# A change to a kernel

A Trainium2 kernel in Tile. Each change is traced through the code before it is run; then its result is given, and at the end why.

## The inputs

From the reference program:

~~~python
kernel_name = 'mk_recurrent_d1_jaxref_r8_570c44'
def setup_inputs(seed: int=0):
    np.random.seed(seed)
    _w = jnp.asarray
    def _L0_attn_setup():
        import jax, jax.numpy as jnp
        import numpy as np
        BLOCK_H = 32
        BLOCK_W = 32
        N_FEAT = 512
        K_FEAT = 512
        key = jax.random.key(seed)
        k1, k2, k3 = jax.random.split(key, 3)
        data = jax.random.normal(k1, (4, 128, K_FEAT), dtype=jnp.float32)
        weight = jax.random.normal(k2, (N_FEAT, K_FEAT), dtype=jnp.float32) * 0.02
        nb, kb = (N_FEAT // BLOCK_H, K_FEAT // BLOCK_W)
        block_pattern = jax.random.randint(k3, (nb, kb), 0, 2, dtype=jnp.int32)
        mask = jnp.repeat(jnp.repeat(block_pattern, BLOCK_H, axis=0), BLOCK_W, axis=1)
        return {'data': data, 'weight': weight, 'mask': mask}
    _L0_attn_in = _L0_attn_setup()
    def _L0_ffn_setup():
        import jax, jax.numpy as jnp
        import numpy as np
        RMS_EPS = 1e-05
        key = jax.random.key(seed)
        k1, k2, k3, k4 = jax.random.split(key, 4)
        B, S, H, I = (1, 256, 512, 1792)
        x = jax.random.normal(k1, (B, S, H), dtype=jnp.float32)
        ln_w = jnp.ones((H,), dtype=jnp.float32)
        gate_w = jax.random.normal(k2, (I, H), dtype=jnp.float32) * 0.02
        up_w = jax.random.normal(k3, (I, H), dtype=jnp.float32) * 0.02
        down_w = jax.random.normal(k4, (H, I), dtype=jnp.float32) * 0.02
        return {'x': x, 'ln_w': ln_w, 'gate_w': gate_w, 'up_w': up_w, 'down_w': down_w}
    _L0_ffn_in = _L0_ffn_setup()
    _d = {'L0_attn_data': _L0_attn_in['data'], 'L0_attn_weight': _L0_attn_in['weight'], 'L0_attn_mask': _L0_attn_in['mask'], 'L0_ffn_ln_w': _L0_ffn_in['ln_w'], 'L0_ffn_gate_w': _L0_ffn_in['gate_w'], 'L0_ffn_up_w': _L0_ffn_in['up_w'], 'L0_ffn_down_w': _L0_ffn_in['down_w']}
    _x0 = _d['L0_attn_data']
    _d['L0_attn_data'] = jax.random.normal(jax.random.fold_in(jax.random.key(seed), 1), (2, 1024, 512), dtype=_x0.dtype)
    del _x0
    return _d
~~~

## The kernel

This version passes the check below. Parts that the changes do not touch are left out, as marked.

~~~python
from contextlib import ExitStack
import concourse.bass as bass
import concourse.tile as tile
from concourse import mybir
from concourse.masks import make_identity
from concourse._compat import with_exitstack
F32 = mybir.dt.float32
I32 = mybir.dt.int32
AF = mybir.ActivationFunctionType
ALU = mybir.AluOpType
AX = mybir.AxisListType
P = 128
W = 512
BLK = 32
EPS = 1e-5
OUTER = (1, 2, 6, 5, 7, 3, 4)
@with_exitstack
def tile_masked_linear_gated_ffn(
    ctx: ExitStack,
    tc: tile.TileContext,
    x: bass.AP,
    x_t: bass.AP,
# ... lines 23 to 28 left out
):
    nc = tc.nc
    NT, H = x.shape
    KC = H // P
    G = gu.shape[0]
    NTT = NT // W
    TT = W // P
# ... lines 36 to 40 left out
    acc_dram = tc.dram_tile([G + 1, P, 4, W], F32, name="acc_dram")
    dw_dram = tc.dram_tile([4, P, G, 256], F32, name="dw_dram")
    const = ctx.enter_context(tc.tile_pool(name="const", bufs=1))
    small = ctx.enter_context(tc.tile_pool(name="small", bufs=2))
    big = ctx.enter_context(tc.tile_pool(name="big", bufs=1))
    ps = ctx.enter_context(tc.tile_pool(name="ps", bufs=1, space=bass.MemoryType.PSUM))
    HD = {1: 0, 2: 1, 3: 2, 5: 3, 6: 4, 7: 5, 4: 6}
    events = []
    EARLY = {}
    def at(pos, fn, *args):
        events.append((pos, len(events), fn, args))
    RINGS = (("B1", 7), ("B2", 7), ("B6", 7), ("B5", 7), ("B7", 7), ("B3", 7), ("B4", 7),
             ("acc", 8), ("v5", 9), ("vc", 4), ("s5", 2), ("s2", 2),
             ("a1", 6), ("free", 3), ("q", 5), ("s", 4), ("c1", 4), ("tmp", 6))
    mem = big.tile([P, sum(n for _, n in RINGS), W], F32, tag="mem", name="mem")
# ... lines 56 to 59 left out
    F = first_slot
    def slot(tag, name=None):
        i, n = ring[tag]
        ring[tag][0] += 1
        return mem[:, first_slot[tag] + i % n, :]
    def slots(i, n):
        return mem[:, i : i + n, :]
    PSB = {"X": 3, "Y": 2, "Z": 1, "V": 2}
    def bank(tag, name):
        return ps.tile([P, W], F32, tag=tag, name=name, bufs=PSB[tag])
    def add(eng, o, a, b, op=ALU.add):
        eng.tensor_tensor(o, a, b, op)
    dve, pool, act = nc.vector, nc.gpsimd, nc.scalar
    lnw_sb = const.tile([P, KC], F32, tag="lnw", name="lnw_sb")
    ident = const.tile([P, P], F32, tag="ident", name="ident")
    blockones = const.tile([P, P], F32, tag="blockones", name="blockones")
    keep = const.tile([P, 4, 16], F32, tag="keep", name="keep")
    ones = const.tile([P, 1], F32, tag="ones", name="ones")
    def constants():
        make_identity(nc, ident)
        nc.gpsimd.memset(ones, 1.0)
        nc.gpsimd.memset(blockones, 0.0)
        for b in range(P // BLK):
            nc.gpsimd.memset(blockones[b * BLK : (b + 1) * BLK, b * BLK : (b + 1) * BLK], 1.0)
    xt, raw, stat = {}, {}, {}
    fac = small.tile([P, 2, 2, TT], F32, tag="fac", name="fac", bufs=1)
    agg = small.tile([P, NTT, TT, 2], F32, tag="agg", name="agg", bufs=1)
    rms = small.tile([P, NTT, TT], F32, tag="rms", name="rms", bufs=1)
    def load_x(t):
        for i in range(TT):
            xt[t, i] = mem[:, (F["B6"], F["B3"] + 2, F["v5"], F["B4"])[t] + i, :]
            nc.sync.dma_start(xt[t, i], x[(t * TT + i) * P : (t * TT + i + 1) * P, :])
    def stats(t, i):
        st = small.tile([P, 6], F32, tag="st", name=f"st_{t}_{i}")
        nc.vector.bn_stats(st, xt[t, i])
        nc.vector.bn_aggr(agg[:, t, i, :], st)
    def factors(t):
        if t < 2:
            scl, nb = fac[:, 0, t, :], fac[:, 1, t, :]
        else:
            scl = small.tile([P, TT], F32, tag="scl", name=f"scl_{t}")
            nb = small.tile([P, TT], F32, tag="nb", name=f"nb_{t}")
        stat[t] = (scl, nb)
        def last():
            nc.vector.reciprocal(scl, scl)
            nc.vector.scalar_tensor_tensor(nb, agg[:, t, :, 0], -1.0, scl, ALU.mult, ALU.mult)
        return [lambda: nc.vector.tensor_scalar(scl, agg[:, t, :, 1], 1.0 + EPS, EPS * EPS, ALU.mult, ALU.add),
                lambda: nc.scalar.activation(scl, scl, AF.Sqrt), last]
    def normalise(t, i, eng, cols=slice(0, W)):
        scl, nb = stat[t]
        v = xt[t, i][:, cols]
        if eng is not act:
            eng.tensor_scalar(v, v, scl[:, i : i + 1], nb[:, i : i + 1], ALU.mult, ALU.add)
            return
        nc.scalar.activation(v, v, AF.Identity, bias=nb[:, i : i + 1], scale=scl[:, i : i + 1])
    pt = {}
    def transpose(t, c, i, tag):
        if (t, c) not in pt:
            pt[t, c] = bank(tag, f"pt_{t}_{c}")
        nc.tensor.transpose(pt[t, c][:, i * P : (i + 1) * P], xt[t, i][:, c * P : (c + 1) * P], ident)
    def evacuate(t, c, eng):
        K, k, Hh, n = c // 2, c % 2, t // 2, t % 2
        tag = {(0, 0): "B1", (1, 0): "B2", (1, 1): "B3"}[K, Hh]
        r = slot("tmp" if (k, n) == (0, 1) else tag, f"raw_{c}_{t}")
        if eng is act:
            nc.scalar.copy(r, pt[t, c])
        else:
            nc.vector.tensor_copy(r, pt[t, c])
        raw[c, t] = r
    def rms_factor():
        def first():
            nc.vector.tensor_scalar_add(rms, agg[:, :, :, 1], EPS)
            nc.vector.reciprocal(rms, rms)
            nc.vector.tensor_mul(rms, agg[:, :, :, 1], rms)
            nc.vector.tensor_scalar_add(rms, rms, EPS)
        return [first, lambda: nc.scalar.activation(rms, rms, AF.Sqrt)]
    def rms_store():
        b = bank("V", "rms_rows")
        nc.tensor.transpose(b[: NTT * TT, :P], rms.rearrange("p t i -> p (t i)"), ident)
        rows = small.tile([NTT * TT, P], F32, tag="rms_rows", name="rms_rows", bufs=1)
        nc.vector.tensor_copy(rows, b[: NTT * TT, :P])
        nc.sync.dma_start(rms_dram.rearrange("(i p) -> i p", p=P), rows)
    rms_bc = {}
    def rms_rows(t):
        rms_bc[t] = mem[:, F["a1"] + t, :]
        nc.sync.dma_start(rms_bc[t], rms_dram[t * W : (t + 1) * W].unsqueeze(0).to_broadcast([P, W]))
    bblk, bop = {}, {}
    def outer_b(q, k, n, eng):
        B = lambda K, H_: pt[2 + n, k] if (K, H_) == (0, 1) else raw[2 * K + k, 2 * H_ + n]
# ... lines 149 to 159 left out
        bblk[q, k, n] = o
    def inner_b(q, m, eng):
        b11, b12, b21, b22 = (bblk.get((q, k, n)) for k in (0, 1) for n in (0, 1))
        if q in (1, 2):
# ... lines 164 to 176 left out
        bop[q, m] = o
    def operand(q, m):
        if m in (1, 2, 3):
            k, n = {1: (0, 0), 2: (1, 0), 3: (1, 1)}[m]
            if q in (1, 2, 3):
                K, Hh = {1: (0, 0), 2: (1, 0), 3: (1, 1)}[q]
                return raw[2 * K + k, 2 * Hh + n]
            return bblk[q, k, n]
        return bop[q, m]
    BLOCKS = (6, 5, 7, 3, 4)
    aq, aop, wblk = {}, {}, {}
    def w_slots(g):
        return (F["s"], F["s"] + 5) if g % 2 else (F["q"], F["a1"] + 4)
    def load_a(g, K):
        aq[g, 0, K] = mem[:, F["a1"] + 2 * (g % 3) + K, :]
        nc.sync.dma_start(aq[g, 0, K], gu[g, 0, K] if g < G else wm[0, K])
    def scaled(o, a, g, K, eng=act):
        if g == G:
            if o is not a:
                nc.scalar.copy(o, a)
            return
        for c in range(2):
            cols, w = slice(c * 256, (c + 1) * 256), lnw_sb[:, 2 * K + c : 2 * K + c + 1]
            if eng is pool:
                nc.gpsimd.tensor_scalar(o[:, cols], a[:, cols], w, None, ALU.mult)
            else:
                nc.scalar.mul(o[:, cols], a[:, cols], w)
    def scale_a(g, K, eng=act):
        scaled(aq[g, 0, K], aq[g, 0, K], g, K, eng)
    def load_block(g):
        i, _ = w_slots(g)
        wblk[g] = [mem[:, i + k, :] for k in range(5)]
        for k, (R, K) in ((1, (1, 0)), (4, (1, 1)), (0, (0, 0)), (3, (0, 1))):
            nc.sync.dma_start(wblk[g][k], gu[g, R, K] if g < G else wm[R, K])
    def outer_a(g):
        b = wblk[g]
        v = {}
        def in_bank(k, K):
            v[k] = bank("V", f"a{k}_{g}")
            scaled(v[k], b[k], g, K)
        return [lambda: scaled(b[2], b[1], g, 0), lambda: scaled(b[4], b[4], g, 1), lambda: in_bank(1, 0),
                lambda: in_bank(0, 0), lambda: add(dve, b[1], v[1], b[4]),
                lambda: add(dve, b[2], v[0], b[2], ALU.subtract), lambda: add(dve, b[0], b[1], v[0], ALU.subtract),
                lambda: in_bank(3, 1), lambda: add(dve, b[3], v[3], b[0], ALU.subtract)]
    mrows = {}
    def load_mask(R, K):
        mrows[R, K] = mem[:, F["q"] + 2 * R + K, :].bitcast(I32)
        nc.sync.dma_start(mrows[R, K], mask[R, K])
    mask_sums = small.tile([P, 4, 16], F32, tag="mask_sums", name="mask_sums", bufs=1)
    def mask_rows(R, K):
        nc.vector.tensor_reduce(mask_sums[:, 2 * R + K, :], mrows[R, K].rearrange("p (b j) -> p b j", j=BLK), AX.X, ALU.add)
    def mask_blocks():
        pm = bank("V", "pm")
        nc.tensor.matmul(pm[:, :64], blockones, mask_sums.rearrange("p a b -> p (a b)"), start=True, stop=True)
        nc.vector.tensor_scalar(keep.rearrange("p a b -> p (a b)"), pm[:, :64], 0.0, None, ALU.is_gt)
    def mask_a(v, R, K):
        v = v.rearrange("p (b j) -> p b j", j=BLK)
        k = keep[:, 2 * R + K, :].unsqueeze(2).to_broadcast([P, 16, BLK])
        nc.gpsimd.tensor_tensor(v, v, k, ALU.mult)
    def inner_a(g, part, k0=0, n=2):
        if part == 1:
            i, si, qs = F["a1"] + 2 * (g % 3), F["s"] + 2 * (g % 2), (1, 2)
        else:
            i, si, qs = *w_slots(g), BLOCKS
        a, s = slots(i + k0, n), slots(si + k0, n)
        a11, a21, a12, a22 = (a[:, :, k * P : (k + 1) * P] for k in range(4))
        s1, s2, s3, s4 = (s[:, :, k * P : (k + 1) * P] for k in range(4))
        for k in range(n):
            aop[g, qs[k0 + k]] = {1: a11[:, k], 2: a12[:, k], 3: s4[:, k], 4: a22[:, k],
                                  5: s1[:, k], 6: s2[:, k], 7: s3[:, k]}
        return [lambda: add(pool, s1, a21, a22), lambda: add(pool, s2, s1, a11, ALU.subtract),
                lambda: add(pool, s4, a12, s2, ALU.subtract), lambda: add(pool, s3, a11, a21, ALU.subtract)]
    rop = {}
    R1 = F["B6"] + 4
    RQ = ([F["B5"] + 1 + k for k in range(6)] + [F["B3"], F["B3"] + 6], [F["B7"] + k for k in range(7)] + [F["B3"] + 1])
    def raw_x(q, k, n, eng=nc.sync):
        o = rop[q, k, n] = mem[:, RQ[q - 1][2 * k + n], :]
        c = 2 * (q - 1) + k
        eng.dma_start(o, x_t[c * P : (c + 1) * P, n * W : (n + 1) * W])
    def raw_t(q, m, eng):
        b11, b12, b21, b22 = (rop[q, k, n] for k in (0, 1) for n in (0, 1))
        o = rop[q, m] = mem[:, RQ[q - 1][{5: 4, 6: 5, 7: 6, 4: 7}[m]], :]
        a, b = {5: lambda: (b12, b11), 6: lambda: (b22, rop[q, 5]), 7: lambda: (b22, b12),
                4: lambda: (b21, rop[q, 6])}[m]()
        add(eng, o, a, b, ALU.subtract)
    def raw_operand(q, m):
        return rop[(q,) + {1: (0, 0), 2: (1, 0), 3: (1, 1)}[m]] if m < 4 else rop[q, m]
    row_sums = small.tile([P, 2, 2], F32, tag="row_sums", name="row_sums", bufs=1)
    def sum_rows(rs, K):
        for r in range(2):
            for c in range(2):
                nc.tensor.matmul(rs[:, 2 * K + r : 2 * K + r + 1], aq[0, 0, K][:, (2 * c + r) * P :][:, :P], ones,
                                 start=c == 0, stop=c == 1, skip_group_check=True)
    def fac_store():
        b = bank("V", "fac_rows")
        nc.tensor.transpose(b[: 4 * TT, :P], fac.rearrange("p a t i -> p (a t i)"), ident)
        rows = small.tile([4 * TT, P], F32, tag="fac_rows", name="fac_rows", bufs=1)
        nc.scalar.copy(rows, b[: 4 * TT, :P])
        nc.sync.dma_start(fac_dram.rearrange("a t (i p) -> (a t i) p", p=P), rows)
        for a in range(2):
            for t in range(2):
                nc.sync.dma_start(fac_bc(a, t), fac_dram[a, t].unsqueeze(0).to_broadcast([P, W]))
    def fac_bc(a, t):
        return mem[:, F["v5"] + 4 + 2 * a + t, :]
    def weights(g, q, m):
        if q < 3 and m in (1, 2, 4):
            return aq[g, 0, q - 1][:, {1: 0, 2: 2, 4: 3}[m] * P :][:, :P]
        return aop[g, q][m]
    def instance(j, g, q, prior, dest, after):
        st = {}
        seeded = j not in (0, 2, 3)
        def mm(m, tag, key, first):
            if first and key not in st:
                st[key] = bank("Y" if key == "z" and j == 3 else tag, f"{key}_{j}")
            nc.tensor.matmul(st[key], weights(g, q, m), (raw_operand if j < 2 else operand)(q, m), start=first and not (key == "z" and seeded),
                             stop=True, skip_group_check=True)
        def seed():
            if seeded:
                st["z"] = bank("Z", f"z_{j}")
                nc.scalar.copy(st["z"], st["x"])
            else:
                st["s1"] = slot("s2" if j == 3 else "s5", f"s1_{j}")
                if prior is None:
                    nc.scalar.copy(st["s1"], st["x"])
                else:
                    add(dve, st["s1"], st["x"], prior(0))
        def snap(key, name, i):
            s = st[name] = slot(name, f"{name}_{j}")
            if prior is None:
                nc.scalar.copy(s, st[key])
            else:
                add(dve, s, st[key], prior(i))
        def total(key, name, i):
            if key == "z" and not seeded:
                name = "s1"
            if name:
                add(dve, dest(i), st[key], st[name])
            elif prior is None:
                nc.scalar.copy(dest(i), st[key])
            else:
                add(dve, dest(i), st[key], prior(i))
        at(EARLY.get((j, 0), EARLY.get((j, 1), 7 * j) + 1), seed)
        for off, m, tag, first, snapshot, out in (
            (0, 1, "X", True, None, None),
            (2, 5, "Y", True, ("s5", 3), None),
            (3, 2, "Z", True, None, (None, 0)),
            (4, 6, "X", False, ("s2", 1), None),
            (6, 3, "Y", False, None, ("s2", 1)),
            (8, 7, "X", False, None, ("s5", 3)),
            (12, 4, "X", False, None, (None, 2)),
        ):
            key, pos = tag.lower(), 7 * j + off
            at(EARLY.get((j, m), pos), mm, m, tag, key, first)
            if j < 2:
                pos = EARLY[j, m]
            if snapshot:
                at(EARLY.get((j, key), pos + 1), snap, key, *snapshot)
            elif out:
                pos += 2.3 if prior is None and m == 2 and seeded else 1
                pos = EARLY.get((j, "z" if m == 2 else ("out", m)), pos)
                at(pos, total, key, *out)
                after(out[1], pos)
    def raw_results(p1, c11, silu, h_out):
        tmp = [mem[:, F["B7"] + k, :] for k in range(7)] + [mem[:, F["B5"] + 1, :]]
        def shift(K, i):
            r, n = divmod(i, 2)
            nc.scalar.mul(tmp[4 * K + i], fac_bc(1, n), row_sums[:, K, r : r + 1])
        pos = 22.0
        for n in (0, 1):
            for i in (n, n + 2):
                at(pos - 0.1, shift, 0, i)
                at(pos, lambda i=i, n=n: add(pool, p1(i), p1(i), fac_bc(0, n), ALU.mult))
                at(pos + 1.5, lambda i=i: add(pool, p1(i), p1(i), tmp[i]))
                at(pos + 2.9, shift, 1, i)
                at(pos + 3, lambda i=i, n=n: add(pool, c11(i), c11(i), fac_bc(0, n), ALU.mult))
                at(pos + 4.5, lambda i=i: add(pool, c11(i), c11(i), tmp[4 + i]))
                at(pos + 6, lambda i=i: add(pool, c11(i), c11(i), p1(i)))
                pos += 7.5
            at(pos + 0.2, *silu(n))
            at(pos + 1.5, *h_out(n))
    def group(g, where):
        def tiles(i):
            return lambda k: mem[:, i + k, :]
        acc, v5, c1 = tiles(F["acc"] + 4 * (g % 2)), tiles(F["v5"] + 4 * (g % 2)), tiles(F["c1"] if g % 2 else F["vc"])
        vc = tiles(F["tmp"] + 2 if g % 2 else F["vc"])
        h11 = tiles(F["a1"])
        gate = {}
        def silu(key, t):
            gate[key] = bank("V", f"gate_{g}_{key[2]}")
            nc.scalar.activation(gate[key], t(), AF.Silu)
        hs, hpos = {}, {}
        def h_out(key, a, b, n):
            nc.vector.tensor_mul(a(), gate[key], b())
            hs[key] = a()
            q = {(0, 0): 1, (1, 0): 2, (1, 1): 3}.get(key[:2])
            if q:
                nc.sync.dma_start(h_dram[HD[q], g, n], a())
        def done(R, Hh, tiles):
            ready = {}
            def after(i, pos):
                r, n = divmod(i, 2)
                if g == G:
                    at(pos + 1, lambda: nc.sync.dma_start(s_dram[2 * R + r, 2 * Hh + n], tiles(i)))
                    return
                ready[i] = pos
                if n in ready and n + 2 in ready:
                    key = (R, Hh, n)
                    p = max(ready[n] + 1.2, ready[n + 2] - 0.5, SILU)
                    at(p, silu, key, lambda: tiles(n))
                    hpos[key] = max(p, ready[n + 2]) + 1.3
                    at(hpos[key], h_out, key, lambda: tiles(n), lambda: tiles(n + 2), n)
            return after
        def summed(dst, src, into, then=None, engines=(pool,) * 4):
            def after(i, pos):
                at(pos + 1.2, lambda: add(engines[i], into(i), dst(i), src(i)))
                if then:
                    then(i, pos + 3.2)
            return after
        nothing = lambda i, pos: None
        setup = {
            1: (None, acc, nothing),
            2: (acc, c1, done(0, 0, c1)),
            6: (acc, acc, nothing),
            5: (None, v5, summed(v5, acc, vc)),
            7: (acc, acc, summed(v5, acc, v5, done(1, 1, v5), (dve, dve, pool, pool) if g < G else (pool,) * 4)),
            3: (vc, vc, done(0, 1, vc)),
            4: (acc, acc, done(1, 0, acc)),
        }
        if g == 0:
            c1 = tiles(F["tmp"] + 2)
            setup.update({1: (None, tiles(R1), nothing), 2: (None, c1, nothing)})
        for q in setup:
            instance(where[g, q], g, q, *setup[q])
        if g == 0:
            raw_results(tiles(R1), c1, lambda n: (silu, (0, 0, n), lambda: c1(n)),
                        lambda n: (h_out, (0, 0, n), lambda: c1(n), lambda: c1(n + 2), n))
        def h_sum(q, n, tile_of, a, b):
            o = hs[q, n] = tile_of()
            add(pool, o, hs[a + (n,)], hs[b + (n,)], ALU.subtract)
            nc.sync.dma_start(h_dram[HD[q], g, n], o)
        sums, rest = slots(F["acc"] + 4 * (g % 2), 4), 7 * where[g, BLOCKS[0]]
        if g:
            at(7 * where[g, 1] + 15, lambda: nc.sync.dma_start(acc_dram[g], sums))
        else:
            at(49, lambda: nc.sync.dma_start(acc_dram[0], slots(R1, 4)))
        at(rest - (14 if g else 6), lambda: nc.sync.dma_start(sums, acc_dram[g]))
        if g < G:
            def again():
                nc.sync.dma_start(slots(F["a1"], 2), h_dram[HD[1], g].rearrange("n p w -> p n w"))
                hs.update({(0, 0, n): h11(n) for n in range(2)})
            at(rest + 24, again)
# ... lines 428 to 439 left out
    def quad_d(i):
        return slots(i, 4).rearrange("p s w -> p (s w)")[:, : G * 256].rearrange("p (f w) -> p f w", w=256)
    def load_d(q, i):
        dq[q] = quad_d(i)
        src = {1: (0, 0), 2: (0, 1), 4: (1, 1)}.get(q)
        nc.sync.dma_start(dq[q], down[src] if src else dw_dram[(6, 3, 7, 5).index(q)])
# ... lines 446 to 448 left out
        (a11, a12, a21, a22), (s3, s1) = (a[:, b] for b in range(4)), (o[:, b] for b in range(2))
        def load():
            for b in range(4):
                nc.sync.dma_start(a[:, b], down[b // 2, b % 2, :, f])
        def store():
            nc.sync.dma_start(dw_dram[0:2, :, f].rearrange("b p w -> p b w"), a[:, 0:2])
            nc.sync.dma_start(dw_dram[2:4, :, f].rearrange("b p w -> p b w"), o)
        v = {}
        def in_bank():
            v[0] = bank("V", f"down_{f}").rearrange("p (b w) -> p b w", w=256)
            nc.scalar.copy(v[0], a[:, 0::2])
        return [load, in_bank, lambda: add(dve, s3, v[0][:, 0], a21, ALU.subtract), lambda: add(dve, s1, v[0][:, 1], a22),
                lambda: add(dve, a11, s1, v[0][:, 0], ALU.subtract), lambda: add(pool, a12, a12, a11, ALU.subtract), store]
    def inner_d(q, i):
        s = slots(i, 3).rearrange("p s w -> p (s w)").rearrange("p (m k w) -> p m k w", m=4, k=K3)
        a11, a21, a12, a22 = (dq[q][:, k : k + K3, r : r + P] for k in (0, K3) for r in (0, P))
        ds[q] = {5: s[:, 0], 6: s[:, 1], 3: s[:, 2], 7: s[:, 3], 1: a11, 2: a12, 4: a22}
        return [lambda: add(pool, s[:, 0], a21, a22), lambda: add(pool, s[:, 1], s[:, 0], a11, ALU.subtract),
                lambda: add(pool, s[:, 2], a12, s[:, 1], ALU.subtract), lambda: add(pool, s[:, 3], a11, a21, ALU.subtract)]
    def load_h(q, i, part):
        n, f0, f1 = part
        if n == 0 and f0 == 0:
            dh[q] = slots(i, 2 * G).rearrange("p (n f) w -> p n f w", n=2)
        nc.sync.dma_start(dh[q][:, n, f0:f1, :], h_dram[HD[q], f0:f1, n].rearrange("f p w -> p f w"))
    def inner_h(q, m, i):
        b11, b12, b21, b22 = (dh[q][:, n, k : k + K3, :] for k in (0, K3) for n in (0, 1))
        t = dt[q, m] = slots(i, K3)
        a, b = {5: lambda: (b12, b11), 6: lambda: (b22, dt[q, 5]),
                7: lambda: (b22, b12), 4: lambda: (b21, dt[q, 6])}[m]()
        add(dve, t, a, b, ALU.subtract)
    def first_h(q, k, i5, i7):
        st = {}
        def in_bank():
            st[0] = bank("V", f"h_{k}")
            nc.scalar.copy(st[0], dh[q][:, 1, k, :])
        def sums():
            for m, i in ((5, i5), (7, i7)):
                dt.setdefault((q, m), slots(i, K3))
            add(dve, dt[q, 5][:, k, :], st[0], dh[q][:, 0, k, :], ALU.subtract)
            add(dve, dt[q, 7][:, k, :], dh[q][:, 1, K3 + k, :], st[0], ALU.subtract)
        return in_bank, sums
    fin, at_later = {}, []
    def load_final(R, Hh, i, slot_s, slot_x):
        r, n = divmod(i, 2)
        t, m = 2 * Hh + n, 2 * R + r
        fin[m, t] = mem[:, slot_s, :], mem[:, slot_x, :]
        nc.sync.dma_start(fin[m, t][0], s_dram[m, t])
        s_tile = fin[m, t][0]
        at_later.append(lambda: nc.gpsimd.tensor_tensor(s_tile, s_tile, rms_bc[t], ALU.mult))
        nc.sync.dma_start(fin[m, t][1], x_t[m * P : (m + 1) * P, t * W : (t + 1) * W])
    def finish(R, Hh, i, y, pos, eng, part=slice(0, W), source=None):
        r, n = divmod(i, 2)
        t, m = 2 * Hh + n, 2 * R + r
        b = {}
        def silu():
            b[0] = bank("V", f"silu_{m}_{t}")
            nc.scalar.activation(b[0][:, part], y[:, part] if source is None else source(), AF.Silu)
        def last():
            add(eng, y[:, part], y[:, part], fin[m, t][1][:, part])
            nc.sync.dma_start(out_t[m * P : (m + 1) * P, t * W : (t + 1) * W][:, part], y[:, part])
        at(pos, silu)
        at(pos + 1.2, lambda: nc.vector.tensor_mul(y[:, part], b[0][:, part], fin[m, t][0][:, part]))
        at(pos + 2.2, last)
    def down_instance(o, q, where_, prior, dest, after):
        st = {}
        def mm(k, key, w, b, first):
            if first and key not in st:
                st[key] = bank(key[0].upper(), f"d{key}_{q}")
            nc.tensor.matmul(st[key], w(), b(), start=first and key != "z", stop=True, skip_group_check=True)
        last_set, parts = q == DOWN[-1], (slice(0, W // 2), slice(W // 2, 3 * W // 4), slice(3 * W // 4, W))
        def last_four(products):
            four = [(lambda k=k: ds[q][4][:, k, :], lambda k=k: dt[q, 4][:, k, :]) for k in range(K3)]
            four.append((lambda: dq[q][:, G - 1, P :], lambda: dh[q][:, 0, G - 1, :]))
            for part in parts:
                for w, b in four:
                    def one(w=w, b=b, part=part):
                        nc.tensor.matmul(st[part.start][:, part], w(), b()[:, part], start=False, stop=True,
                                         skip_group_check=True)
                    products.append((one, (part.stop - part.start) / W))
        def base_of_last():
            for part, tag in zip(parts, "XXY"):
                st[part.start] = bank(tag, f"part_{part.start}")
                add(dve, st[part.start][:, part], st["x"][:, part], prior(2)[:, part])
        products = []
        for m, key in ((1, "x"), (5, "y"), (6, "x"), (2, "z"), (None, "z"), (None, "v"), (7, "x"), (3, "y"), (None, "y"),
                       (4, "x"), (None, "x")):
# ... lines 535 to 547 left out
        pos = where_(21)
# ... lines 549 to 554 left out
        def seed():
            st["z"] = bank("Z", f"dz_{q}")
            nc.scalar.copy(st["z"], st["x"])
        def snap(key, name, i):
            s = st[name] = slot(name)
            if prior is None:
                nc.scalar.copy(s, st[key])
            else:
                add(dve, s, st[key], prior(i))
        def total(key, i, name):
            if name:
                add(dve, dest(i), st[key], st[name])
            elif prior is None:
                nc.scalar.copy(dest(i), st[key])
            else:
                add(dve, dest(i), st[key], prior(i))
# ... lines 571 to 574 left out
        for k, key, i, name in ((13, "z", 0, None), (17, "x", 3, "s5"), (21, "y", 1, "s2"), (25, "x", 2, None)):
# ... lines 576 to 583 left out
    QUADS = ((0, 0), (1, 0), (0, 1), (1, 1))
    order = [(g, q) for g in range(G + 1) for q in (1, 2)]
    order += [(g, q) for g in range(G + 1) for q in BLOCKS]
    where = {gq: j for j, gq in enumerate(order)}
    N = len(order)
    END = 7 * N
    T = lambda us: (us - 9.9) / 0.86
    EARLY.update({(0, 1): T(4.5), (0, 2): T(5.4), (0, 5): T(6.2), (0, 6): T(7.1), (1, 1): T(8.0), (0, 3): T(8.8),
                  (0, 7): T(9.7), (1, 2): T(10.5), (1, 5): T(11.4), (0, 4): T(12.2), (1, 6): T(13.1), (1, 3): T(13.9),
                  (1, 7): T(14.8), (1, 4): T(16.9), (0, "z"): T(7.5), (1, "z"): T(11.4), (1, ("out", 4)): T(18.6),
                  (2, 1): T(17.4), (2, 2): T(18.3), (3, 1): T(20.0), (3, 2): T(20.9),
                  (2, 0): T(21.9), (2, "z"): 16.5, (3, 0): 18.3, (3, "z"): 18.6, (2, "x"): 18.5})
    SILU = 26.2
    at(T(-10), constants)
    at(T(-10), load_a, 0, 0)
    at(T(-10), lambda: nc.scalar.dma_start(lnw_sb, ln_w))
    at(T(-10), raw_x, 1, 0, 0, nc.scalar)
    for k, n in ((1, 0), (0, 1), (1, 1)):
        at(T(-10), raw_x, 1, k, n)
    at(T(-10), load_a, 0, 1)
    for k, n in ((0, 0), (1, 0), (0, 1), (1, 1)):
        at(T(-10), raw_x, 2, k, n)
    at(T(-10), load_x, 0)
    for K in range(2):
        at(T(-10), load_a, 1, K)
    at(T(-10), load_x, 1)
    at(T(-10), load_x, 2)
    for K in range(2):
        at(T(-10), load_a, 2, K)
    at(T(-10), load_x, 3)
    def plan(pos, step, todo):
        for i, fn in enumerate(todo):
            at(pos + step * i, fn)
    def warm(n, b):
        for _ in range(n):
            nc.tensor.matmul(b[:, :P], ident, ident, start=True, stop=True, skip_group_check=True)
    at(T(1.4), lambda: warm(8, bank("V", "idle")))
    at(T(4.0), scale_a, 0, 0)
    at(T(6.3), scale_a, 0, 1)
    for us, q, m, eng in ((5.3, 1, 5, dve), (6.0, 1, 6, dve), (6.8, 1, 7, dve), (7.0, 1, 4, pool), (8.6, 2, 5, dve),
                          (9.3, 2, 6, dve), (9.6, 2, 7, pool), (9.7, 2, 4, pool)):
        at(T(us), raw_t, q, m, eng)
    plan(T(4.9), 0, inner_a(0, 1, 0, 1))
    plan(T(8.0), 0, inner_a(0, 1, 1, 1))
    rs = {}
    def row_sums_of(K):
        if not rs:
            rs[0] = bank("V", "row_sums")
        sum_rows(rs[0], K)
        if K:
            nc.scalar.copy(row_sums.rearrange("p a b -> p (a b)"), rs[0][:, :4])
    at(T(17.0), row_sums_of, 0)
    at(T(21.2), row_sums_of, 1)
    at(T(22.4), fac_store)
    for t, p, step in ((0, T(14.3), 0), (1, T(20.3), 0), (2, 39.2, 1.2), (3, 39.3, 1.2)):
        plan(p, step, factors(t))
    for i in range(TT):
        at(T((10.1, 11.8, 12.6, 13.4)[i]), stats, 0, i)
        at(T((15.8, 16.6, 18.0, 19.0)[i]), stats, 1, i)
        for h, cols in enumerate((slice(0, W // 2), slice(W // 2, W))):
            if i < 3:
                at(T((15.3, 16.0)[h] + 0.1 * i), normalise, 0, i, act if h == 0 or i == 0 else pool, cols)
            if i < 2:
                at(T(21.5 + 0.9 * h + 0.4 * i), normalise, 1, i, act, cols)
            elif i == 3:
                at(T(22.1 + 0.4 * h), normalise, 1, i, dve, cols)
        if i == 3:
            at(T(14.7), normalise, 0, i, dve)
        if i == 2:
            at(T(21.5), normalise, 1, i, dve)
        for c in range(KC):
            at(T((16.4, 16.6, 19.1, 19.3)[c] + 0.01 * i), transpose, 0, c, (3, 0, 1, 2)[i], "VYYX"[c])
            at((T(22.5), T(22.6), 16.1, 18.05)[c] + 0.01 * i, transpose, 1, c, ((0, 2, 1, 3), (2, 3, 0, 1))[c // 2][i], "XVVV"[c])
    at(T(13.0), scale_a, 1, 0, pool)
    at(T(13.1), scale_a, 1, 1, pool)
    for c in range(KC):
        at(T((17.0, 17.6, 19.4, 20.0)[c]), evacuate, 0, c, act)
        at((19.6, 15.85, 20.0, 18.7)[c], evacuate, 1, c, act)
    for pos, q, m, eng in ((15.3, 1, 5, dve), (15.8, 1, 6, dve), (17.1, 1, 7, dve), (17.95, 2, 5, dve), (16.7, 1, 4, pool),
                           (18.9, 2, 6, dve), (21.2, 2, 7, dve), (19.0, 2, 4, pool)):
        at(pos, inner_b, q, m, eng)
    for q in (1, 2):
        for k in (0, 1):
            for n in (0, 1):
                at(22, outer_b, q, k, n, None)
    for i in range(TT):
        at(24.0 + 2.2 * i, stats, 2, i)
        at(32.0 + 2.2 * i, stats, 3, i)
        at((44.0, 51.0, 55.2, 58.2)[i], normalise, 2, i, act)
        at(42.0 + 2.2 * i, normalise, 3, i, dve)
    plan(39.4, 1.2, rms_factor())
    for t, p0 in ((3, 51.5), (2, 65.5)):
        n = t % 2
        for k, c in enumerate((2, 3, 0, 1)):
            for i in range(TT):
                at(p0 + 2 * k + 0.01 * i, transpose, t, c, i, "V")
# ... lines 680 to 692 left out
        for off, m, eng in ((0, 5, dve), (3, 6, dve), (5.5, 7, pool), (7.5, 4, pool)):
# ... lines 694 to 697 left out
        for K in range(2):
# ... lines 699 to 709 left out
        def block_sums(g=g):
            for k, fn in enumerate(outer_a(g)):
                todo[g, k] = fn
# ... lines 713 to 722 left out
    for i, (R, K) in enumerate(QUADS):
# ... lines 724 to 733 left out
    DOWN = (1, 2, 6, 5, 7, 3, 4)
    def D(o):
        return lambda k: free[25 * o + k] if 25 * o + k < 25 * len(DOWN) else free[25 * o + k - 1] + 1
    H0, H1 = F["B1"], F["B6"]
    TS = [F["B7"] + K3 * k for k in range(5)]
    first_t = {5: F["q"] - 1, 7: F["vc"], 6: F["a1"], 4: TS[1]}
    b11, b12, b21, b22, e0, e1 = (0, 0, K3), (1, 0, K3), (0, K3, 2 * K3), (1, K3, 2 * K3), (0, G - 1, G), (1, G - 1, G)
# ... lines 741 to 749 left out
        for part, pos in parts:
# ... lines 751 to 762 left out
        def weight_sums(q=q, i=F["q"] + 2 - 3 * (o % 2), o=o):
            for k, fn in enumerate(inner_d(q, i)):
                later[o, k] = fn
# ... lines 766 to 773 left out
    for (R, Hh), pos in (((0, 0), [D(0)(16)] * 4), ((1, 1), [D(2)(8)] * 4),
                         ((0, 1), [D(4)(20), D(4)(24), D(5)(3), D(5)(7)]),
                         ((1, 0), [D(5)(18), D(5)(22), D(6)(1), D(6)(5)])):
        for i, p in zip((0, 3, 1, 2), pos):
            at(p, load_final, R, Hh, i, fin_slots[0][i], fin_slots[1][i])
            at(p + 9, lambda: at_later.pop(0)())
    def finishing(R, Hh, y, lag, eng):
        return lambda i, pos: finish(R, Hh, i, y(i), pos + lag, eng)
    def y_sum(into, lag, then=None):
        def after(i, pos):
            at(pos + 1.2, lambda: add(pool, into(i), yv5(i), yacc(i)))
            if then:
                then(i, pos + lag)
        return after
    setup = {
        1: (None, yacc, lambda i, pos: None),
        2: (yacc, yc, finishing(0, 0, yc, 1.2, pool)),
        6: (yacc, yacc, lambda i, pos: None),
        5: (None, yv5, y_sum(yc, 0)),
        7: (yacc, yacc, y_sum(yv5, 3.2, finishing(1, 1, yv5, 0, pool))),
# ... lines 794 to 799 left out
        for _, _, fn, args in sorted(events, key=lambda e: e[:2]):
            fn(*args)
def kernel(**inputs):
# ... lines 803 to 805 left out
    def a(name):
        return np.asarray(inputs[name])
    x = a("L0_attn_data")
    B, S, H = x.shape
    KC = H // P
    G = a("L0_ffn_gate_w").shape[0] // P // 2
    def quads(m):
        return m.reshape(2, 2, P, 2, 2, P).transpose(0, 3, 5, 4, 1, 2).reshape(2, 2, P, 4 * P)
    def gate_up(m):
        return m.reshape(2, G, P, 2, 2, P).transpose(1, 0, 3, 5, 4, 2)[:, :, :, :, :, None, :]
    gu = np.concatenate([gate_up(a("L0_ffn_gate_w")), gate_up(a("L0_ffn_up_w"))], axis=5)
    down = a("L0_ffn_down_w").reshape(2, 2, P, 2, G, P)
    laid = {
        "x": x.reshape(B * S, H),
        "x_t": x.reshape(B * S, H).T,
        "ln_w": a("L0_ffn_ln_w").reshape(KC, P).T,
        "gu": gu.reshape(G, 2, 2, P, 4 * P),
        "wm": quads(a("L0_attn_weight")),
        "mask": quads(a("L0_attn_mask")),
# ... lines 825 to 828 left out
    for name, m in laid.items():
        m = np.ascontiguousarray(m)
        arrays[f"in_{name}"] = m
        args.append(
            nc.dram_tensor(f"in_{name}", m.shape, mybir.dt.from_np(m.dtype), kind="ExternalInput").ap()
        )
    args.append(nc.dram_tensor("out_0", (H, B * S), F32, kind="ExternalOutput").ap())
# ... lines 836 to 840 left out
~~~

## The check

Each version is built for the chip and then run in the instruction-level simulator with its race detector on. The run must end, and the outputs must be finite and agree with the reference within bounds. A version can fail by a data race, a semaphore race, a deadlock, NaN or inf, wrong values, a read of memory that it has not written, or a refusal by the build. The simulator fills memory that was never written with NaN and refuses most reads of bytes that still belong to an earlier tile. Tile gives a tile its slot at its first write; tiles of one tag take their slots in the order in which the code first writes them, while other ready work may be reordered; a deadlock over slots is found when the kernel is built. The race detector takes semaphore waits and drains, with what follows from them, as order. Queue order serves between TensorE's matmuls and transposes, except in the row-tile case below; on another engine it does not order a compute instruction's write after an earlier compute instruction's read, whatever the distance. It also counts as data races, when nothing orders them, two engines on one PSUM bank and 32-partition quadrant, reads included; two matmuls from different row tiles of one tiling mode into one bank and quadrant; and two Pool instructions in which different Q7 cores both read or both write the same 16 partitions, the cores being counted from each operand's start partition. A wait on an engine's compute instruction covers its earlier compute instructions. Most reads of SBUF or PSUM bytes last written under another tensor's name are refused, padding included.

## Change 1, to the kernel above

~~~diff
--- before.py
+++ after.py
@@ -75,9 +75,11 @@
     blockones = const.tile([P, P], F32, tag="blockones", name="blockones")
     keep = const.tile([P, 4, 16], F32, tag="keep", name="keep")
     ones = const.tile([P, 1], F32, tag="ones", name="ones")
+    root = const.tile([P, 1], F32, tag="root", name="root")
     def constants():
+        nc.gpsimd.memset(ones, 1.0)
+        nc.scalar.activation(root, ones, AF.Sqrt)
         make_identity(nc, ident)
-        nc.gpsimd.memset(ones, 1.0)
         nc.gpsimd.memset(blockones, 0.0)
         for b in range(P // BLK):
             nc.gpsimd.memset(blockones[b * BLK : (b + 1) * BLK, b * BLK : (b + 1) * BLK], 1.0)
@@ -108,8 +110,8 @@
     def normalise(t, i, eng, cols=slice(0, W)):
         scl, nb = stat[t]
         v = xt[t, i][:, cols]
-        if eng is not act:
-            eng.tensor_scalar(v, v, scl[:, i : i + 1], nb[:, i : i + 1], ALU.mult, ALU.add)
+        if eng is dve:
+            nc.vector.tensor_scalar(v, v, scl[:, i : i + 1], nb[:, i : i + 1], ALU.mult, ALU.add)
             return
         nc.scalar.activation(v, v, AF.Identity, bias=nb[:, i : i + 1], scale=scl[:, i : i + 1])
     pt = {}
@@ -248,25 +250,25 @@
                 lambda: add(pool, s4, a12, s2, ALU.subtract), lambda: add(pool, s3, a11, a21, ALU.subtract)]
     rop = {}
     R1 = F["B6"] + 4
-    RQ = ([F["B5"] + 1 + k for k in range(6)] + [F["B3"], F["B3"] + 6], [F["B7"] + k for k in range(7)] + [F["B3"] + 1])
-    def raw_x(q, k, n, eng=nc.sync):
-        o = rop[q, k, n] = mem[:, RQ[q - 1][2 * k + n], :]
-        c = 2 * (q - 1) + k
-        eng.dma_start(o, x_t[c * P : (c + 1) * P, n * W : (n + 1) * W])
-    def raw_t(q, m, eng):
-        b11, b12, b21, b22 = (rop[q, k, n] for k in (0, 1) for n in (0, 1))
-        o = rop[q, m] = mem[:, RQ[q - 1][{5: 4, 6: 5, 7: 6, 4: 7}[m]], :]
-        a, b = {5: lambda: (b12, b11), 6: lambda: (b22, rop[q, 5]), 7: lambda: (b22, b12),
-                4: lambda: (b21, rop[q, 6])}[m]()
+    RQ = [F["B5"] + 1 + k for k in range(6)] + [F["B3"], F["B3"] + 1]
+    def raw_x(k, n):
+        o = rop[k, n] = mem[:, RQ[2 * k + n], :]
+        nc.sync.dma_start(o, x_t[k, n])
+    def raw_t(m, eng):
+        b11, b12, b21, b22 = (rop[k, n] for k in (0, 1) for n in (0, 1))
+        o = rop[m] = mem[:, RQ[{5: 4, 6: 5, 7: 6, 4: 7}[m]], :]
+        a, b = {5: lambda: (b12, b11), 6: lambda: (b22, rop[5]), 7: lambda: (b22, b12), 4: lambda: (b21, rop[6])}[m]()
         add(eng, o, a, b, ALU.subtract)
-    def raw_operand(q, m):
-        return rop[(q,) + {1: (0, 0), 2: (1, 0), 3: (1, 1)}[m]] if m < 4 else rop[q, m]
-    row_sums = small.tile([P, 2, 2], F32, tag="row_sums", name="row_sums", bufs=1)
-    def sum_rows(rs, K):
+    row_sums = small.tile([P, 2], F32, tag="row_sums", name="row_sums", bufs=1)
+    def sum_rows():
+        b = bank("V", "row_sums")
         for r in range(2):
             for c in range(2):
-                nc.tensor.matmul(rs[:, 2 * K + r : 2 * K + r + 1], aq[0, 0, K][:, (2 * c + r) * P :][:, :P], ones,
+                nc.tensor.matmul(b[:, r : r + 1], aq[0, 0, 0][:, (2 * c + r) * P :][:, :P], ones,
                                  start=c == 0, stop=c == 1, skip_group_check=True)
+        nc.scalar.copy(row_sums, b[:, :2])
+    def fac_bc(a, t):
+        return mem[:, F["v5"] + 4 + 2 * a + t, :]
     def fac_store():
         b = bank("V", "fac_rows")
         nc.tensor.transpose(b[: 4 * TT, :P], fac.rearrange("p a t i -> p (a t i)"), ident)
@@ -276,26 +278,24 @@
         for a in range(2):
             for t in range(2):
                 nc.sync.dma_start(fac_bc(a, t), fac_dram[a, t].unsqueeze(0).to_broadcast([P, W]))
-    def fac_bc(a, t):
-        return mem[:, F["v5"] + 4 + 2 * a + t, :]
     def weights(g, q, m):
         if q < 3 and m in (1, 2, 4):
             return aq[g, 0, q - 1][:, {1: 0, 2: 2, 4: 3}[m] * P :][:, :P]
         return aop[g, q][m]
     def instance(j, g, q, prior, dest, after):
         st = {}
-        seeded = j not in (0, 2, 3)
+        seeded = j > 2
         def mm(m, tag, key, first):
             if first and key not in st:
-                st[key] = bank("Y" if key == "z" and j == 3 else tag, f"{key}_{j}")
-            nc.tensor.matmul(st[key], weights(g, q, m), (raw_operand if j < 2 else operand)(q, m), start=first and not (key == "z" and seeded),
+                st[key] = bank("Y" if key == "z" and j == 2 else tag, f"{key}_{j}")
+            nc.tensor.matmul(st[key], weights(g, q, m), operand(q, m) if j else rop[{1: (0, 0), 2: (1, 0), 3: (1, 1)}.get(m, m)], start=first and not (key == "z" and seeded),
                              stop=True, skip_group_check=True)
         def seed():
             if seeded:
                 st["z"] = bank("Z", f"z_{j}")
                 nc.scalar.copy(st["z"], st["x"])
             else:
-                st["s1"] = slot("s2" if j == 3 else "s5", f"s1_{j}")
+                st["s1"] = slot("s2" if j == 2 else "s5", f"s1_{j}")
                 if prior is None:
                     nc.scalar.copy(st["s1"], st["x"])
                 else:
@@ -327,7 +327,7 @@
         ):
             key, pos = tag.lower(), 7 * j + off
             at(EARLY.get((j, m), pos), mm, m, tag, key, first)
-            if j < 2:
+            if j == 0:
                 pos = EARLY[j, m]
             if snapshot:
                 at(EARLY.get((j, key), pos + 1), snap, key, *snapshot)
@@ -336,22 +336,19 @@
                 pos = EARLY.get((j, "z" if m == 2 else ("out", m)), pos)
                 at(pos, total, key, *out)
                 after(out[1], pos)
-    def raw_results(p1, c11, silu, h_out):
-        tmp = [mem[:, F["B7"] + k, :] for k in range(7)] + [mem[:, F["B5"] + 1, :]]
-        def shift(K, i):
+    def raw_results(p1, c1, silu, h_out):
+        tmp = [mem[:, F["B7"] + k, :] for k in range(4)]
+        def shift(i):
             r, n = divmod(i, 2)
-            nc.scalar.mul(tmp[4 * K + i], fac_bc(1, n), row_sums[:, K, r : r + 1])
-        pos = 22.0
+            nc.scalar.mul(tmp[i], fac_bc(1, n), row_sums[:, r : r + 1])
+        pos = CONVERT
         for n in (0, 1):
             for i in (n, n + 2):
-                at(pos - 0.1, shift, 0, i)
+                at(pos + 0.5, shift, i)
                 at(pos, lambda i=i, n=n: add(pool, p1(i), p1(i), fac_bc(0, n), ALU.mult))
                 at(pos + 1.5, lambda i=i: add(pool, p1(i), p1(i), tmp[i]))
-                at(pos + 2.9, shift, 1, i)
-                at(pos + 3, lambda i=i, n=n: add(pool, c11(i), c11(i), fac_bc(0, n), ALU.mult))
-                at(pos + 4.5, lambda i=i: add(pool, c11(i), c11(i), tmp[4 + i]))
-                at(pos + 6, lambda i=i: add(pool, c11(i), c11(i), p1(i)))
-                pos += 7.5
+                at(pos + 3, lambda i=i: add(pool, c1(i), c1(i), p1(i)))
+                pos += 4.5
             at(pos + 0.2, *silu(n))
             at(pos + 1.5, *h_out(n))
     def group(g, where):
@@ -403,22 +400,19 @@
             4: (acc, acc, done(1, 0, acc)),
         }
         if g == 0:
-            c1 = tiles(F["tmp"] + 2)
-            setup.update({1: (None, tiles(R1), nothing), 2: (None, c1, nothing)})
+            p1 = tiles(R1)
+            setup.update({1: (None, p1, nothing), 2: (None, c1, nothing)})
         for q in setup:
             instance(where[g, q], g, q, *setup[q])
         if g == 0:
-            raw_results(tiles(R1), c1, lambda n: (silu, (0, 0, n), lambda: c1(n)),
+            raw_results(p1, c1, lambda n: (silu, (0, 0, n), lambda: c1(n)),
                         lambda n: (h_out, (0, 0, n), lambda: c1(n), lambda: c1(n + 2), n))
         def h_sum(q, n, tile_of, a, b):
             o = hs[q, n] = tile_of()
             add(pool, o, hs[a + (n,)], hs[b + (n,)], ALU.subtract)
             nc.sync.dma_start(h_dram[HD[q], g, n], o)
         sums, rest = slots(F["acc"] + 4 * (g % 2), 4), 7 * where[g, BLOCKS[0]]
-        if g:
-            at(7 * where[g, 1] + 15, lambda: nc.sync.dma_start(acc_dram[g], sums))
-        else:
-            at(49, lambda: nc.sync.dma_start(acc_dram[0], slots(R1, 4)))
+        at(7 * where[g, 1] + 15 if g else 38, lambda: nc.sync.dma_start(acc_dram[g], sums if g else slots(R1, 4)))
         at(rest - (14 if g else 6), lambda: nc.sync.dma_start(sums, acc_dram[g]))
         if g < G:
             def again():
@@ -495,7 +489,7 @@
         nc.sync.dma_start(fin[m, t][0], s_dram[m, t])
         s_tile = fin[m, t][0]
         at_later.append(lambda: nc.gpsimd.tensor_tensor(s_tile, s_tile, rms_bc[t], ALU.mult))
-        nc.sync.dma_start(fin[m, t][1], x_t[m * P : (m + 1) * P, t * W : (t + 1) * W])
+        nc.sync.dma_start(fin[m, t][1], x_t[m, t])
     def finish(R, Hh, i, y, pos, eng, part=slice(0, W), source=None):
         r, n = divmod(i, 2)
         t, m = 2 * Hh + n, 2 * R + r
@@ -587,26 +581,23 @@
     where = {gq: j for j, gq in enumerate(order)}
     N = len(order)
     END = 7 * N
-    T = lambda us: (us - 9.9) / 0.86
-    EARLY.update({(0, 1): T(4.5), (0, 2): T(5.4), (0, 5): T(6.2), (0, 6): T(7.1), (1, 1): T(8.0), (0, 3): T(8.8),
-                  (0, 7): T(9.7), (1, 2): T(10.5), (1, 5): T(11.4), (0, 4): T(12.2), (1, 6): T(13.1), (1, 3): T(13.9),
-                  (1, 7): T(14.8), (1, 4): T(16.9), (0, "z"): T(7.5), (1, "z"): T(11.4), (1, ("out", 4)): T(18.6),
-                  (2, 1): T(17.4), (2, 2): T(18.3), (3, 1): T(20.0), (3, 2): T(20.9),
-                  (2, 0): T(21.9), (2, "z"): 16.5, (3, 0): 18.3, (3, "z"): 18.6, (2, "x"): 18.5})
-    SILU = 26.2
+    T = lambda us: (us - 11.4) / 0.86
+    EARLY.update({(0, 1): T(4.6), (0, 2): T(5.4), (0, 5): T(6.5), (0, 6): T(7.4), (0, 3): T(8.3), (0, 7): T(9.1), (0, 4): T(10.8),
+                  (0, "z"): T(10.72), (0, ("out", 7)): T(10.7), (0, ("out", 3)): T(10.75),
+                  (1, 1): T(14.0), (1, 2): T(14.9), (2, 1): T(15.8), (2, 2): T(16.6), (1, 0): 8.8, (1, "z"): 9.5, (2, 0): 10.6,
+                  (2, "z"): 11.6, (1, "x"): 11.5})
+    SILU, CONVERT = 26.2, 14.5
     at(T(-10), constants)
+    at(T(-10), lambda: nc.scalar.dma_start(lnw_sb, ln_w))
     at(T(-10), load_a, 0, 0)
-    at(T(-10), lambda: nc.scalar.dma_start(lnw_sb, ln_w))
-    at(T(-10), raw_x, 1, 0, 0, nc.scalar)
-    for k, n in ((1, 0), (0, 1), (1, 1)):
-        at(T(-10), raw_x, 1, k, n)
+    for k, n in ((0, 0), (1, 0), (0, 1), (1, 1)):
+        at(T(-10), raw_x, k, n)
+    at(T(-10), lambda: nc.gpsimd.tensor_copy(mem[:, F["B6"], 0:1], rop[0, 0][:, 0:1]))
+    at(T(-10), load_x, 0)
     at(T(-10), load_a, 0, 1)
-    for k, n in ((0, 0), (1, 0), (0, 1), (1, 1)):
-        at(T(-10), raw_x, 2, k, n)
-    at(T(-10), load_x, 0)
+    at(T(-10), load_x, 1)
     for K in range(2):
         at(T(-10), load_a, 1, K)
-    at(T(-10), load_x, 1)
     at(T(-10), load_x, 2)
     for K in range(2):
         at(T(-10), load_a, 2, K)
@@ -619,59 +610,53 @@
             nc.tensor.matmul(b[:, :P], ident, ident, start=True, stop=True, skip_group_check=True)
     at(T(1.4), lambda: warm(8, bank("V", "idle")))
     at(T(4.0), scale_a, 0, 0)
-    at(T(6.3), scale_a, 0, 1)
-    for us, q, m, eng in ((5.3, 1, 5, dve), (6.0, 1, 6, dve), (6.8, 1, 7, dve), (7.0, 1, 4, pool), (8.6, 2, 5, dve),
-                          (9.3, 2, 6, dve), (9.6, 2, 7, pool), (9.7, 2, 4, pool)):
-        at(T(us), raw_t, q, m, eng)
+    for us, m, eng in ((5.8, 5, dve), (6.6, 6, dve), (6.7, 7, pool), (6.8, 4, pool)):
+        at(T(us), raw_t, m, eng)
     plan(T(4.9), 0, inner_a(0, 1, 0, 1))
-    plan(T(8.0), 0, inner_a(0, 1, 1, 1))
-    rs = {}
-    def row_sums_of(K):
-        if not rs:
-            rs[0] = bank("V", "row_sums")
-        sum_rows(rs[0], K)
-        if K:
-            nc.scalar.copy(row_sums.rearrange("p a b -> p (a b)"), rs[0][:, :4])
-    at(T(17.0), row_sums_of, 0)
-    at(T(21.2), row_sums_of, 1)
-    at(T(22.4), fac_store)
-    for t, p, step in ((0, T(14.3), 0), (1, T(20.3), 0), (2, 39.2, 1.2), (3, 39.3, 1.2)):
+    at(T(10.9), sum_rows)
+    at(T(17.3), fac_store)
+    at(T(11.5), lambda: warm(3, bank("V", "idle")))
+    for t, p, step in ((0, T(10.65), 0), (1, T(16.4), 0), (2, 38.2, 1.2), (3, 38.3, 1.2)):
         plan(p, step, factors(t))
     for i in range(TT):
-        at(T((10.1, 11.8, 12.6, 13.4)[i]), stats, 0, i)
-        at(T((15.8, 16.6, 18.0, 19.0)[i]), stats, 1, i)
-        for h, cols in enumerate((slice(0, W // 2), slice(W // 2, W))):
-            if i < 3:
-                at(T((15.3, 16.0)[h] + 0.1 * i), normalise, 0, i, act if h == 0 or i == 0 else pool, cols)
+        at(T(7.3 + 0.82 * i), stats, 0, i)
+        at(T(13.0 + 0.82 * i), stats, 1, i)
+        for h, cols in enumerate((slice(W // 2, W), slice(0, W // 2))):
             if i < 2:
-                at(T(21.5 + 0.9 * h + 0.4 * i), normalise, 1, i, act, cols)
+                at(T(11.9 + 0.9 * h + 0.4 * i), normalise, 0, i, act, cols)
+                at(T(17.2 + 0.9 * h + 0.4 * i), normalise, 1, i, act, cols)
             elif i == 3:
-                at(T(22.1 + 0.4 * h), normalise, 1, i, dve, cols)
+                at(T(17.8 + 0.4 * h), normalise, 1, i, dve, cols)
         if i == 3:
-            at(T(14.7), normalise, 0, i, dve)
+            at(T(12.5), normalise, 0, i, dve)
         if i == 2:
-            at(T(21.5), normalise, 1, i, dve)
+            at(T(11.9), normalise, 0, i, dve)
+            at(T(17.2), normalise, 1, i, dve)
         for c in range(KC):
-            at(T((16.4, 16.6, 19.1, 19.3)[c] + 0.01 * i), transpose, 0, c, (3, 0, 1, 2)[i], "VYYX"[c])
-            at((T(22.5), T(22.6), 16.1, 18.05)[c] + 0.01 * i, transpose, 1, c, ((0, 2, 1, 3), (2, 3, 0, 1))[c // 2][i], "XVVV"[c])
-    at(T(13.0), scale_a, 1, 0, pool)
-    at(T(13.1), scale_a, 1, 1, pool)
+            d = (c + 2) % KC
+            at(T((12.8, 12.9, 15.2, 15.3)[d] + 0.01 * i), transpose, 0, c, ((2, 0, 1, 3), (2, 3, 0, 1))[d // 2][i], "XYYX"[d])
+            at((T(17.7), T(17.8), 9.1, 11.05)[d] + 0.01 * i, transpose, 1, c, ((0, 2, 1, 3), (2, 3, 0, 1))[d // 2][i], "XVVV"[d])
+    at(T(9.5), scale_a, 0, 1, pool)
+    plan(T(12.5), 0, inner_a(0, 1, 1, 1))
+    at(T(14.4), scale_a, 1, 0, pool)
+    at(T(14.5), scale_a, 1, 1, pool)
     for c in range(KC):
-        at(T((17.0, 17.6, 19.4, 20.0)[c]), evacuate, 0, c, act)
-        at((19.6, 15.85, 20.0, 18.7)[c], evacuate, 1, c, act)
-    for pos, q, m, eng in ((15.3, 1, 5, dve), (15.8, 1, 6, dve), (17.1, 1, 7, dve), (17.95, 2, 5, dve), (16.7, 1, 4, pool),
-                           (18.9, 2, 6, dve), (21.2, 2, 7, dve), (19.0, 2, 4, pool)):
+        d = (c + 2) % KC
+        at(T((13.3, 13.9, 15.6, 16.1)[d]), evacuate, 0, c, act)
+        at((12.6, 8.75, 13.0, 11.7)[d], evacuate, 1, c, act)
+    for pos, q, m, eng in ((8.3, 2, 5, dve), (8.7, 2, 6, dve), (10.1, 2, 7, dve), (10.95, 1, 5, dve), (9.7, 2, 4, pool),
+                           (11.9, 1, 6, dve), (14.2, 1, 7, dve), (12.0, 1, 4, pool)):
         at(pos, inner_b, q, m, eng)
     for q in (1, 2):
         for k in (0, 1):
             for n in (0, 1):
-                at(22, outer_b, q, k, n, None)
+                at(15, outer_b, q, k, n, None)
     for i in range(TT):
-        at(24.0 + 2.2 * i, stats, 2, i)
-        at(32.0 + 2.2 * i, stats, 3, i)
+        at(21.0 + 2.5 * i, stats, 2, i)
+        at(31.0 + 1.8 * i, stats, 3, i)
         at((44.0, 51.0, 55.2, 58.2)[i], normalise, 2, i, act)
-        at(42.0 + 2.2 * i, normalise, 3, i, dve)
-    plan(39.4, 1.2, rms_factor())
+        at(40.5 + 2.4 * i, normalise, 3, i, dve)
+    plan(38.4, 1.2, rms_factor())
     for t, p0 in ((3, 51.5), (2, 65.5)):
         n = t % 2
         for k, c in enumerate((2, 3, 0, 1)):
@@ -817,7 +802,7 @@
     down = a("L0_ffn_down_w").reshape(2, 2, P, 2, G, P)
     laid = {
         "x": x.reshape(B * S, H),
-        "x_t": x.reshape(B * S, H).T,
+        "x_t": x.reshape(-1, W, KC, P).transpose(2, 0, 3, 1),
         "ln_w": a("L0_ffn_ln_w").reshape(KC, P).T,
         "gu": gu.reshape(G, 2, 2, P, 4 * P),
         "wm": quads(a("L0_attn_weight")),
~~~

### Trace

1. The diff, hunk by hunk.
 - `constants`: new const tile `root`, a Sqrt on ScalarE from `ones`; the memset of `ones` moves first.
 - `normalise`: only dve takes the `tensor_scalar` path.
 - `RQ`, `raw_x`, `raw_t`: raw operands for q=1 only, in mem slots of B5 and B3; `x_t` is indexed `[k, n]`.
 - `row_sums` becomes [P,2]; `sum_rows` uses one V bank. `fac_bc` moves.
 - `instance`: `seeded = j > 2`; z_2 goes to tag Y; s1 of j=2 goes to ring s2; only j=0 is raw.
 - `raw_results`: four tmp slots in B7, start `CONVERT`.
 - `group`: c1 of g=0 moves from tmp+2 to vc; the `acc_dram[0]` store moves to 38.
 - `load_final`: `x_t[m, t]`.
 - Schedule: new `T`, EARLY, loads, a one-column Pool copy, raw_t, sums, fac_store, warm, factors, stats, normalise, transposes, evacuations, inner_b, rms_factor.
 - Host: `x_t` is laid out as [KC, NTT, P, W].

2. `root`: the write `nc.gpsimd.memset(ones, 1.0)` precedes `nc.scalar.activation(root, ones, AF.Sqrt)` in the code. Both operands are [P,1] fp32 in SBUF, legal for ScalarE. The result has no reader. Closed.

3. Layout: `x.reshape(-1, W, KC, P).transpose(2, 0, 3, 1)` gives [4, 4, 128, 512], index (feature chunk, token tile, feature, token). `raw_x(k, n)` and `x_t[m, t]` both take a [128,512] block, the same values as the old slices.

4. Slots, if the rings are laid out in RINGS order (the lines that fill `first_slot` are left out): B6=14, B5=21, B7=28, B3=35, v5=57, vc=66. `RQ` is 22..27, 35, 36. xt[0] is 14..17, xt[1] is 37..40, p1 (`R1`) is 18..21, tmp is 28..31, fac_bc is 61..64. Does any pair collide? None of these sets overlap. The Pool copy into slot 14 column 0 precedes `load_x, 0`, which overwrites it after an ordinary dependency.

5. j=0, with T(us)=(us-11.4)/0.86. scale_a is at -8.60, mm1 at -7.91, inner_a at -7.56, mm2 at -6.98, seed at -6.91. raw_t 5 at -6.51 precedes mm5 at -5.70; raw_t 6 at -5.58 precedes mm6 at -4.65; raw_t 7 at -5.47 precedes mm7 at -2.67; raw_t 4 at -5.35 precedes mm4 at -0.70. The x snapshot at -3.65 precedes mm7. The totals are at -0.814 (3), -0.791 (0), -0.756 (1) and 0.30 (2). The x total for m=7 comes before mm4 adds to the bank. In order.

6. j=1 and j=2. Evacuations of t=0: c=2 at 2.21, c=3 at 2.91, c=0 at 4.88, c=1 at 5.47. The readers are mm(1,1) at 3.02, mm(1,2) at 4.07, mm(2,1) at 5.12 and mm(2,2) at 6.05, each later. Ring s5: seed0 [0], snap0 [1], seed1 [0] at 8.8, snap1 [1] at 10, snap2 [0] at 17 after z_1's total at 9.5. Ring s2: snap0 [0], seed2 [1] at 10.6, snap1 [0] at 11.5, snap2 [1] at 19 after z_2's total at 11.6. All values are consumed before reuse.

7. Accumulation bits for seeded j=3: Z was written by z_0 and z_1 with start true over 512 columns and 128 partitions. The Trainium skill's PSUM page says engine writes leave the bits alone and a matmul without the first flag adds where the bit is set. The seed copy into Z at 22 is therefore added to. Closed for the bank.

8. Banks. X: x_0 ends at 0.30, pt[0,2] runs 1.63 to 2.21, x_1 starts at 3.02, pt[0,1] runs 4.54 to 5.47, x_2 starts at 5.12, pt[1,2] at 7.33. No more than three are live. V: fac_rows at 6.86, pt[1,3] at 7.44, pt[1,0] at 9.1, pt[1,1] at 11.05. `inner_b` is partly left out, so its exact release points are not guessed at.

9. `raw_results`: i=0 at 14.5, i=2 at 19, i=1 at 23.5, i=3 at 28. For i=2, c1(2) is written at 20 and added to at 22. The last p1 change is 29.5, before the store at 38. g=2 first writes vc at 39, after h_out at 34. Closed.

10. Statistics for t=0: `stats` ends at T(9.76)=-1.91, factors at -0.87, normalise from 0.58. For t=1: stats end at 4.72, factors at 5.81, normalise from 6.74. Both hold.

11. Statistics for t=3: stats are at 31.0, 32.8, 34.6, 36.4. The tuple `(3, 38.3, 1.2)` feeds `at(pos + step * i, fn)`: variance at 38.3, Sqrt at 39.5, `last` at 40.7. `last` holds both the reciprocal of `scl` and the only write of `nb`. The consumer is `at(40.5 + 2.4 * i, normalise, 3, i, dve)`: i=0 at 40.5, i=1 at 42.9, i=3 at 47.7. Does i=0 come before `last`? `sorted(events, key=lambda e: e[:2])` puts 40.5 ahead of 40.7, so yes. In the old numbers `last` was at 41.7 and the reader at 42.0.

12. What is read at 40.5: `nc.vector.tensor_scalar(v, v, scl[:, i : i + 1], nb[:, i : i + 1], ...)`. For t=3 `nb` is the tile `nb_3`, made by `small.tile` with no earlier write. Could `nb_2` have filled the slot? Its own `last` is at 38.2+2.4=40.6, also later, and t<2 uses `fac`. No write to tag nb precedes this read. Tile draws dependencies from code order, so nothing makes the read wait for `last`. `scl_3` is also still the square root, not its reciprocal.

13. t=2: `last` at 40.6, first normalise at 44. Closed. rms_factor starts at 38.4 after stats end at 36.4. Closed.

14. Weighing: the certain fault is normalise(3, 0) reading `nb_3` before its only write, on every schedule. The wrong `scl_3` would give wrong values, but the unwritten read is met in the same instruction. The forecast is a refused read of memory never written; a refusal already in the build, for a tile read before it has a slot, is the lesser alternative.

Verdict before the run: it reads memory that it has not written, or goes out of bounds (chance of passing: 3 in 100).

### Result

The version read memory that it had not written, or went out of bounds.

~~~text
RuntimeError: Attempt to read data for sbuf tensor nb_3_90 (id: 21) accessed memory that's uninitialized
~~~

## Trying a fix

Steps 11 and 12 found this: `nb_3_90` is `nb_3`, read at 40.5 before `last` at 40.7. The reader must follow. The same slip: token tile 1's block 3 is normalised at T(17.8)=7.44, after its c=2 transpose at T(17.7)+0.03=7.36.

~~~diff
--- before.py
+++ after.py
@@ -627,5 +627,5 @@
                 at(T(17.2 + 0.9 * h + 0.4 * i), normalise, 1, i, act, cols)
             elif i == 3:
-                at(T(17.8 + 0.4 * h), normalise, 1, i, dve, cols)
+                at(T(17.6 + 0.4 * h), normalise, 1, i, dve, cols)
         if i == 3:
             at(T(12.5), normalise, 0, i, dve)
@@ -656,5 +656,5 @@
         at(31.0 + 1.8 * i, stats, 3, i)
         at((44.0, 51.0, 55.2, 58.2)[i], normalise, 2, i, act)
-        at(40.5 + 2.4 * i, normalise, 3, i, dve)
+        at(40.8 + 2.4 * i, normalise, 3, i, dve)
     plan(38.4, 1.2, rms_factor())
     for t, p0 in ((3, 51.5), (2, 65.5)):
~~~

At 40.8 the first reader follows `last`, so both factors are written and final; the fourth, at 48.0, still precedes the transposes from 51.5. The upper half of block 3 is now normalised at 7.21, after the factors at 5.81 and before 7.36. No tile, slot or bank is added. The remaining risk is another fault hidden behind the refused read, perhaps over V banks or left-out lines. Chance of passing: 83 in 100.

The patched version passed the check.

The run confirms that the patched version passes, though it was not run on a chip. Moving the first reader to 40.8 cures the refused read and adds no order beyond the true dependence. The T(17.6) hunk was not run alone: it mends an order that the code shows, but no run proves its need. The patch gives up only the change's positions for the four normalisations of token tile 3 and for the two halves of token tile 1's block 3. The printed lines show no further place to mend.

## Why change 1 failed

The deciding rule comes from the code: the order of the sorted events, `sorted(events, key=lambda e: e[:2])`, is the program order. Tile derives dependencies from that order, so it cannot make a read wait for a write traced after it. Before the change `last` at 41.7 stood ahead of the reader at 42.0.

The same rule governs the second slip, which the code shows. A transpose traced before an in-place normalisation takes the old values, and the later write only waits for that read. Both accesses are ordered and the bytes are initialised, so only a comparison of values could report it. Before the change block 3 of token tile 1 was normalised from T(22.1), ahead of the transposes from T(22.5).

A chip would be harmed (not run). The row tile would be scaled by the square root instead of its reciprocal and shifted by whatever bytes `nb_3` held. In the second case one block would reach the transpose unnormalised.

The trace in hindsight. Step 11 decided the run: `last` at 40.7 against a first reader at 40.5. Step 12 named the unwritten tile, and also the unreciprocated `scl_3`, which has the same cause; in the patched version 40.8 follows 40.7.

Step 10 holds for what it compares: the statistics, the factors and the first normalisation. No step compared the later normalisations of t=1 with their transposes. The upper half of block 3 was normalised at T(17.8)=7.44, while its c=2 transpose stood at 7.36. The patched version puts that normalisation at T(17.6)=7.21.

Step 14 left a refusal by the build open; the message settles that as a read refused in the simulator. Step 4 assumed the RINGS order, and step 8 left the releases in `inner_b` open. The verdict rested on neither.

To carry over. Where a kernel is emitted by sorting events on hand-set positions, and a change moves a plan of several events, its consumers, or both, compare the event that makes the last write a consumer needs (start plus step times index) with that consumer's position, for every tile index; at equal positions the event registered first comes first. Do the same for each in-place update and the reader of its result, block by block.
